# A change to a kernel

A Trainium2 kernel in Tile for eight cores. Each change is traced through the code before it is run; then its result is given, and at the end why.

## The inputs

From the reference program:

~~~python
kernel_name = 'mk_adaln_d1_jaxref_r8_92bda3'
~~~

The reference program's inputs, by name, type and shape, before any split over the cores:

~~~text
L0_attn_x: bfloat16 [4, 1024, 128]
L0_attn_Wq: bfloat16 [128, 128]
L0_attn_Wk: bfloat16 [128, 128]
L0_attn_Wv: bfloat16 [128, 128]
L0_attn_Wo: bfloat16 [128, 128]
L0_ffn_rw1: bfloat16 [128, 128]
L0_ffn_rb1: bfloat16 [128]
L0_ffn_rw2: bfloat16 [128, 8]
L0_ffn_rb2: bfloat16 [8]
L0_ffn_we1: bfloat16 [8, 128, 512]
L0_ffn_be1: bfloat16 [8, 512]
L0_ffn_we2: bfloat16 [8, 512, 128]
L0_ffn_be2: bfloat16 [8, 128]
L0_c: bfloat16 [4, 128]
L0_wmod: bfloat16 [128, 768]
~~~

## The kernel

This version passes the check below. Parts that the changes do not touch are left out, as marked.

~~~python
import math
from collections import deque
from contextlib import ExitStack
import numpy as np
import concourse.bass as bass
from concourse import mybir
F32 = mybir.dt.float32
F32R = mybir.dt.float32r
BF = mybir.dt.bfloat16
AF = mybir.ActivationFunctionType
OP = mybir.AluOpType
AX = mybir.AxisListType
PSUM = bass.MemoryType.PSUM
ET = mybir.EngineType
D = 128
NT = 8
NQ = 4
NH = 16
# ... lines 19 to 26 stand in the diff
def _rope_table():
    pos = np.arange(1024, dtype=np.float32)
    fr = np.exp(np.arange(0, HD, 2, dtype=np.float32) * np.float32(-math.log(10000.0) / HD)).astype(np.float32)
    ang = (pos[:, None] * fr[None, :]).astype(np.float32)
    return np.concatenate([np.cos(ang), -np.sin(ang)], axis=1).astype(np.float32)
def _const_table():
    t = np.zeros((128, 132), np.float32)
    t[:, 0:128] = np.eye(128)
    r = np.arange(128) // 32
    t[:, 128] = (r % 2 == 0)
    t[:, 129] = (r % 2 == 1)
    t[:, 130] = EPS
    t[:, 131] = -0.5
    return t
def kernel(tc, ins, outs):
    nc = tc.nc
    out = outs[0]
    x, c = ins["L0_attn_x"], ins["L0_c"]
    table = nc.inline_tensor(_rope_table(), name="rope_table")
    const_d = nc.inline_tensor(_const_table(), name="const_table")
    own0 = (nc.sync.partition_id() % 2) * 512
    own_t = (nc.gpsimd.partition_id() % 2) * 4
    with ExitStack() as es:
        cst = es.enter_context(tc.sbuf_pool(name="cst", bufs=1))
        wrk = es.enter_context(tc.sbuf_pool(name="wrk", bufs=2))
        pex = es.enter_context(tc.tile_pool(name="pex", bufs=3, space=PSUM))
        pmx = es.enter_context(tc.tile_pool(name="pmx", bufs=2, space=PSUM))
        pms = es.enter_context(tc.tile_pool(name="pms", bufs=1, space=PSUM))
        es.enter_context(tc.manual_schedule(engines={ET.PE, ET.DVE, ET.Activation, ET.Pool}))
        def ex1(shape=(128, 512), dt=F32):
            return pex.tile(list(shape), dt, tag="ex", name="ex")
        def mx2():
            return pmx.tile([128, 2, 512], F32, tag="mx", name="mx")
        def ms1(shape, dt=F32):
            return pms.tile(list(shape), dt, tag="ms", name="ms")
        def rows(t, n):
            return t.rearrange("(t p) d -> p t d", p=128)
        xt = cst.tile([128, NT, 128], BF, name="xt")
        wqkv = cst.tile([128, 3, 128], BF, name="wqkv")
        cb = cst.tile([128, 1], BF, name="cb")
        nc.scalar.dma_start(out=cb[:], in_=c[:, :].rearrange("o d -> d o"))
        nc.sync.dma_start(out=xt[:, 0:4, :], in_=rows(x[0, 0:512, :], 4))
        nc.sync.dma_start(out=xt[:, 4:8, :], in_=rows(x[0, 512:1024, :], 4))
        cf = cst.tile([128, 132], F32, name="cf")
        nc.gpsimd.dma_start(out=cf[:], in_=const_d[:, :])
        wmod = cst.tile([128, 768], BF, name="wmod")
        nc.gpsimd.dma_start(out=wmod[:], in_=ins["L0_wmod"][:, :])
        for i, n in enumerate(("L0_attn_Wk", "L0_attn_Wv", "L0_attn_Wq")):
            nc.sync.dma_start(out=wqkv[:, i, :], in_=ins[n][:, :])
        tab = cst.tile([128, NT, 8], F32, name="tab")
        tabq = cst.tile([128, NQ, 8], F32, name="tabq")
        nc.sync.dma_start(out=tab[:], in_=rows(table[:, :], 8))
        nc.sync.dma_start(out=tabq[:], in_=rows(table[bass.ds(own0, 512), :], 4))
        pack = cst.tile([128, 128], BF, name="pack")
        nc.vector.memset(pack[:], 0.0)
        xq = cst.tile([128, NQ, 128], BF, name="xq")
        nc.sync.dma_start(out=pack[0:32, :], in_=ins["L0_ffn_be1"][:, :].rearrange("e (b h) -> (e b) h", h=128))
        nc.sync.dma_start(out=pack[32:33, :], in_=ins["L0_ffn_rb1"][:].rearrange("(o d) -> o d", o=1))
        wo = cst.tile([128, 128], BF, name="wo")
        nc.sync.dma_start(out=wo[:], in_=ins["L0_attn_Wo"][:, :])
        rw1b = cst.tile([128, 128], BF, name="rw1b")
        nc.sync.dma_start(out=rw1b[:], in_=ins["L0_ffn_rw1"][:, :])
        rw2b = cst.tile([128, 8], BF, name="rw2b")
        nc.sync.dma_start(out=rw2b[:], in_=ins["L0_ffn_rw2"][:, :])
        rb2b = cst.tile([1, 8], BF, name="rb2b")
        nc.sync.dma_start(out=rb2b[:], in_=ins["L0_ffn_rb2"][:].rearrange("(o d) -> o d", o=1))
        be2b = cst.tile([1, NE, 128], BF, name="be2b")
        nc.sync.dma_start(out=be2b[:], in_=ins["L0_ffn_be2"][:, :].rearrange("(o e) d -> o e d", o=1))
        nc.sync.dma_start(out=xq[:], in_=rows(x[0, bass.ds(own0, 512), :], 4))
        we1 = cst.tile([128, NE, 512], BF, name="we1")
        we2 = cst.tile([128, NE, 4, 128], BF, name="we2")
        for e in range(0, NE, 4):
            nc.sync.dma_start(out=we2[:, e:e + 4], in_=ins["L0_ffn_we2"][e:e + 4].rearrange("e (b p) d -> p (e b) d", p=128).rearrange("p (e b) d -> p e b d", b=4))
        for e0 in (0, 4):
            nc.sync.dma_start(out=we1[:, e0:e0 + 4, :], in_=ins["L0_ffn_we1"][e0:e0 + 4].rearrange("e d h -> d e h"))
        idf, maskE, maskO, epsc, nhalf = cf[:, 0:128], cf[:, 128:129], cf[:, 129:130], cf[:, 130:131], cf[:, 131:132]
# ... lines 103 to 115 stand in the diff
        onesb = cst.tile([1, 2, 128], BF, name="onesb")
        nc.gpsimd.memset(onesb[:, 0, :], 2.0)
        nc.gpsimd.memset(onesb[:, 1, :], 1.0)
        idb = cst.tile([128, 128], BF, name="idb")
        sc = cst.tile([128, 2], F32, name="sc")
        sch = cst.tile([128, 2], BF, name="sch")
        nc.scalar.activation(sc[:, 0:1], cb[:], AF.Tanh, scale=0.5)
        nc.scalar.activation(warm[:, 0:1], warm[:, 1:2], AF.Sqrt)
        nc.vector.tensor_copy(idb[:], idf)
        nc.vector.tensor_scalar(sc[:, 0:1], sc[:, 0:1], 1.0, 0.5, OP.add, OP.mult)
        nc.vector.tensor_tensor(sc[:, 1:2], sc[:, 0:1], cb[:], OP.mult)
        st = cst.tile([128, NT, 6], F32, name="st")
        mv = cst.tile([128, NT, 2], F32, name="mv")
        rs = cst.tile([128, NT], F32, name="rs")
        def stats(t4):
            for t in range(4 * t4, 4 * t4 + 4):
                nc.vector.bn_stats(st[:, t, :], xt[:, t, :])
            for t in range(4 * t4, 4 * t4 + 4):
                nc.vector.bn_aggr(mv[:, t, :], st[:, t, :])
            nc.scalar.activation(rs[:, 4 * t4:4 * t4 + 4], mv[:, 4 * t4:4 * t4 + 4, 1], AF.Sqrt, bias=epsc)
        stats(0)
        nc.vector.tensor_copy(sch[:, 0:1], sc[:, 1:2])
        nc.vector.reciprocal(rs[:, 0:4], rs[:, 0:4])
        nc.vector.tensor_tensor(sch[:, 1:2], sc[:, 1:2], sch[:, 0:1], OP.subtract)
        mps = ms1([128, 6])
        mod = cst.tile([128, 6], F32, name="mod")
        sa, ca1, sb, cb1 = mod[:, 0:1], mod[:, 1:2], mod[:, 3:4], mod[:, 4:5]
        W = cst.tile([128, 256], F32R, name="W")
        hT = cst.tile([128, NT, 128], F32R, name="hT")
        def make_xh(t, eng=nc.vector):
            xh = wrk.tile([128, 128], F32, tag="xh", name="xh", bufs=8)
            eng.tensor_scalar(xh[:], xt[:, t, :], mv[:, t, 0:1], rs[:, t:t + 1], OP.subtract, OP.mult)
            return xh
        def transpose_h(t4, xhs):
            tp = ex1()
            for t in range(4):
                nc.tensor.transpose(tp[:, t * 128:(t + 1) * 128], xhs[t][:], idf)
            nc.scalar.activation(hT[:, 4 * t4:4 * t4 + 4, :].rearrange("p a b -> p (a b)"), tp[:], AF.Identity, bias=sa, scale=ca1)
# ... lines 154 to 156 left out
                nc.tensor.matmul(mps[:, m:m + 1], lhsT=wmod[:, m * 128:(m + 1) * 128], rhs=sch[:, k:k + 1], start=(k == 0), stop=(k == 1))
        wps = ex1([128, 3, 128], BF)
        for i in range(3):
            nc.tensor.transpose(wps[:, i, :], wqkv[:, i, :], idb[:])
        nc.scalar.copy(W[:, 0:64], wps[:, 0, 0::2])
        nc.scalar.copy(W[:, 64:192], wps[:, 1, :])
        nc.scalar.mul(W[:, 192:256], wps[:, 2, 0::2], 1.0 / math.sqrt(HD))
        nc.vector.tensor_copy(mod[:], mps[:])
        nc.vector.tensor_scalar(mod[:, 1:5:3], mod[:, 1:5:3], 1.0, None, OP.add)
        transpose_h(0, xh0)
        stats(1)
        nc.vector.reciprocal(rs[:, 4:8], rs[:, 4:8])
        xh1 = [make_xh(t, nc.gpsimd if t == 7 else nc.vector) for t in range(4, 8)]
        kr = cst.tile([128, NT, NH, 8], F32, name="kr")
        qr = cst.tile([128, NQ, NH, 8], F32, name="qr")
        def kv(t4):
            pr = mx2()
            prv = pr[:].rearrange("p a (t c) -> p (a t) c", t=2)
            for i in range(4):
                nc.tensor.matmul(prv[:, i, 0:192], lhsT=hT[:, 4 * t4 + i, :], rhs=W[:, 0:192], start=True, stop=True)
            return prv
        def rope(src, dst, tb, t0):
            s4 = slice(t0, t0 + 4)
# ... lines 180 to 185 stand in the diff
        def spin(n):
            for _ in range(n):
                nc.tensor.matmul(wm[:], lhsT=idb[:], rhs=xt[:, 0:4, :].rearrange("p t d -> p (t d)"), start=True, stop=True)
        p0 = kv(0)
        transpose_h(1, xh1)
# ... lines 191 to 196 stand in the diff
        spin(3)
        pq = ex1([128, 4, 64])
        for i in range(4):
# ... lines 200 to 209 stand in the diff
            if g == 0:
                vcopy(p1, 1)
            nc.scalar.copy(QN[:, g, :, :, 0:8], qr[:, :, hs, :])
            nc.gpsimd.tensor_copy(KN[:, g, :, :, 16:24], kr[:, :, hs, :])
            nc.gpsimd.tensor_copy(QN[:, g, :, :, 8:16], qr[:, :, hs, :])
        def split_b(g, eng):
# ... lines 216 to 250 stand in the diff
        gbcb, gbsb = gm[:, 4:5], gm[:, 5:6]
        woT = cst.tile([128, 128], BF, name="woT")
        wos = cst.tile([128, 128], BF, name="wos")
        rb1h = cst.tile([128, 1], F32, name="rb1h")
        rw1 = cst.tile([128, 128], F32, name="rw1")
        rw2 = cst.tile([128, 8], F32, name="rw2")
        rb2 = cst.tile([1, 8], F32, name="rb2")
        dg = cst.tile([128, 3, 128], F32, name="dg")
        GB = cst.tile([128, 3, 128], F32, name="GB")
        w2s = cst.tile([128, NE, 4, 128], BF, name="w2s")
        be2s = cst.tile([1, NE, 128], BF, name="be2s")
        be1T = pk[:, 0:32]
        rb1 = pk[:, 32:33]
        def gates():
            g2, m2 = gm[:, 0:2], mod[:, 2:6:3]
            nc.vector.tensor_scalar(gm[:, 2:4], m2, 0.0, 2.0, OP.is_ge, OP.mult)
            nc.vector.scalar_tensor_tensor(g2, m2, -1.0, m2, OP.mult, OP.max)
            nc.vector.tensor_scalar(g2, g2, 0.25, None, OP.max)
            nc.vector.scalar_tensor_tensor(g2, gm[:, 2:4], -1.0, g2, OP.add, OP.mult)
        def gates_pool():
            nc.gpsimd.tensor_tensor(gbcb, gb, cb1, OP.mult)
            nc.gpsimd.tensor_tensor(gbsb, gb, sb, OP.mult)
            nc.gpsimd.tensor_scalar(wos[:], wo[:], ga, None, OP.mult)
            for i, s in enumerate((gb, gbcb, gbsb)):
                nc.gpsimd.tensor_scalar(dg[:, i, :], idf, s, None, OP.mult)
            nc.gpsimd.tensor_copy(rw1[:], rw1b[:])
            nc.gpsimd.tensor_scalar(rw2[:], rw2b[:], 0.5, None, OP.mult)
            nc.gpsimd.tensor_copy(rb2[:], rb2b[:])
# ... lines 279 to 295 stand in the diff
                nc.gpsimd.tensor_tensor(be2s[:], be2b[:], GB[0:1, 0, :].unsqueeze(1).to_broadcast([1, NE, 128]), OP.mult)
        ctx = cst.tile([128, NQ, NH, 8], BF, name="ctx")
        x1 = cst.tile([128, NQ, 128], F32, name="x1")
        h2T = cst.tile([128, 512], F32, name="h2T")
        h2b = cst.tile([128, 512], BF, name="h2b")
        wts = cst.tile([128, NQ, 8], F32, name="wts")
        acc = cst.tile([128, NQ, 128], F32, name="acc")
        acc2 = cst.tile([128, NQ, 128], F32, name="acc2")
        fin = cst.tile([128, NQ, 128], BF, name="fin")
# ... lines 305 to 317 stand in the diff
            def s2():
                ap_ = ps()
                nc.tensor.matmul(ap_, lhsT=idb[:], rhs=xq[:, qt, :], start=True, stop=False)
# ... lines 321 to 327 stand in the diff
                nc.vector.bn_stats(st2[:, 0:6], d["x1"])
                nc.vector.bn_aggr(st2[:, 6:8], st2[:, 0:6])
                r2 = wrk.tile([128, 2], F32, tag="r2", name="r2")
                nc.gpsimd.tensor_scalar(r2[:, 0:1], st2[:, 7:8], EPS, None, OP.add)
                nc.gpsimd.tensor_tensor(r2[:, 1:2], r2[:, 0:1], nhalf, OP.pow)
                if tail:
                    nc.vector.tensor_copy(x1[:, qt, :], d["x1"])
                d["st2"], d["r2"] = st2, r2
            def s3a():
                d["xh2"] = wrk.tile([128, 128], F32, tag="xh2", name="xh2")
                nc.vector.tensor_scalar(d["xh2"][:], x1[:, qt, :], d["st2"][:, 6:7], d["r2"][:, 1:2], OP.subtract, OP.mult)
            def s3():
                hp = ps()
                nc.tensor.transpose(hp, d["xh2"][:], idf)
                if tail:
# ... lines 343 to 349 stand in the diff
                nc.gpsimd.tensor_tensor(acc[:, qt, :], x1[:, qt, :], GB[:, 2, :], OP.add)
                nc.gpsimd.tensor_tensor(acc[:, qt, :], acc[:, qt, :], t1[:], OP.add)
            def s4():
                zp = ps()
                nc.tensor.matmul(zp, lhsT=rw1[:], rhs=h2T[:, q0:q0 + 128], start=True, stop=True)
# ... lines 355 to 364 stand in the diff
                nc.vector.scalar_tensor_tensor(d["sz"][:], d["th"][:], 1.0, d["zb"][:], OP.add, OP.mult)
            def s5():
                lp = ps()[:, 0:8]
                nc.tensor.matmul(lp, lhsT=d["sz"][:], rhs=rw2[:], start=True, stop=False)
                nc.tensor.matmul(lp, lhsT=ones[0:1, :], rhs=rb2[:], start=False, stop=True)
                d["lg"] = wrk.tile([128, 8], F32, tag="lg", name="lg")
                cp_(d["lg"][:], lp)
            def s6():
                lg = d["lg"]
                tm = wrk.tile([128, 10], F32, tag="tm", name="tm")
                nc.vector.max(tm[:, 0:8], lg[:])
                nc.vector.tensor_scalar(tm[:, 8:9], tm[:, 0:1], tm[:, 1:2], -0.5, OP.add, OP.mult)
                d["tm"] = tm
            def s6b():
# ... lines 379 to 385 stand in the diff
        def down(hS, hsl, qt, e4, parts=1, pool=ex1):
            d = {}
            def mm(e_lo, e_hi):
# ... lines 389 to 395 stand in the diff
                        nc.tensor.matmul(dn[:, ei, :], lhsT=hS[:, 4 * e4 + ei, b, hsl], rhs=w2s[:, 4 * e4 + ei, b, :], start=False, stop=(b == 3), skip_group_check=True)
            def comb():
                dn = d["dn"]
                for ei in range(4):
                    e = 4 * e4 + ei
                    w = wts[:, qt, e:e + 1]
                    if e == 1:
                        nc.vector.tensor_scalar(acc2[:, qt, :], dn[:, ei, :], w, None, OP.mult)
                    else:
                        a = (acc, acc2)[e % 2][:, qt, :]
                        nc.vector.scalar_tensor_tensor(a, dn[:, ei, :], w, a, OP.mult, OP.add)
                if e4 == 1:
                    nc.vector.tensor_tensor(fin[:, qt, :], acc[:, qt, :], acc2[:, qt, :], OP.add)
            r = [lambda a=a: mm(a, a + 4 // parts) for a in range(0, 4, 4 // parts)]
            r.append(comb)
            return r
        every = cst.tile([128, NQ, 8, 128], BF, name="every")
        ov = out[:, :, :].rearrange("b (r t p) d -> p t (b r) d", p=128, t=4)
        def gather(q0, n):
            for qt in range(q0, q0 + n):
                with tc.collective(replica_groups=[list(range(8))], shared_outs=[every[:, qt]], sems=1) as cc:
                    (recv,) = cc.sems
                    cc.remote_dma_broadcast_einops(every[:, qt], fin[:, qt, :], remote_sem=recv, repeat="R p f -> S p R f")
# ... lines 419 to 503 stand in the diff
            if part != 1:
                nc.tensor.matmul(dst, lhsT=pack[:], rhs=idb[:, 4 * e:4 * e + 4].unsqueeze(2).to_broadcast([128, 4, 128]), start=True, stop=False, skip_group_check=True)
            if part != 0:
                for b in range(4):
                    nc.tensor.matmul(dst[:, b * 128:(b + 1) * 128], lhsT=we1[:, e, b * 128:(b + 1) * 128], rhs=h2b[:, q0:q0 + 128], start=False, stop=(b == 3), skip_group_check=True)
# ... lines 509 to 625 stand in the diff
        store(2, nc.sync)
        store(3, nc.scalar)
~~~

## The check

Each version is built for the chip and then run in the instruction-level simulator with its race detector on. The run must end, and the outputs must be finite and agree with the reference within bounds. A version can fail by a data race, a semaphore race, a deadlock, NaN or inf, wrong values, a read of memory that it has not written, or a refusal by the build. The simulator fills memory that was never written with NaN and refuses most reads of bytes that still belong to an earlier tile. Tile gives a tile its slot at its first write; tiles of one tag take their slots in the order in which the code first writes them, while other ready work may be reordered; a deadlock over slots is found when the kernel is built. The race detector takes semaphore waits and drains, with what follows from them, as order. Queue order serves between TensorE's matmuls and transposes, except in the row-tile case below; on another engine it does not order a compute instruction's write after an earlier compute instruction's read, whatever the distance. It also counts as data races, when nothing orders them, two engines on one PSUM bank and 32-partition quadrant, reads included; two matmuls from different row tiles of one tiling mode into one bank and quadrant; and two Pool instructions in which different Q7 cores both read or both write the same 16 partitions, the cores being counted from each operand's start partition. A wait on an engine's compute instruction covers its earlier compute instructions. Most reads of SBUF or PSUM bytes last written under another tensor's name are refused, padding included.

## Change 1, to the kernel above

~~~diff
--- before.py
+++ after.py
@@ -19,8 +19,9 @@
 HD = 8
 NE = 8
 EPS = 1e-5
-ORDER = (0, 2, 1, 3)
-LEAD = 5
+SHIFT = 64.0
+NB = 64
+PVD = 2
 def input_shard_spec():
     b = ("core_a", "core_b")
     return {"L0_attn_x": (b, None, None), "L0_c": (b, None)}
@@ -103,13 +104,16 @@
         V = cst.tile([128, NT, NH, 9], BF, name="V")
         KN = cst.tile([128, 4, NT, 4, 32], BF, name="KN")
         QN = cst.tile([128, 4, NQ, 4, 32], BF, name="QN")
+        KCN = cst.tile([128, 4, 2, 4, 32], BF, name="KCN")
         warm = cst.tile([128, 2], F32, name="warm")
         nc.vector.memset(warm[:], 1.0)
         nc.scalar.activation(warm[:, 0:1], warm[:, 1:2], AF.Exp)
         for g in range(4):
-            nc.vector.memset(KN[:, g, :, :, 24:32], 0.0)
-            nc.vector.memset(KN[:, g, :, :, 24:25], -1.0)
-            nc.vector.memset(QN[:, g, :, :, 24:32], 0.0)
+            nc.gpsimd.memset(KN[:, g, :, :, 24:32], 0.0)
+            nc.gpsimd.memset(KN[:, g, :, :, 24:27], -1.0)
+            nc.gpsimd.memset(QN[:, g, :, :, 24:32], 0.0)
+            nc.gpsimd.memset(QN[:, g, :, :, 26:27], SHIFT)
+            nc.gpsimd.memset(KCN[:, g], 0.0)
         nc.vector.memset(V[:, :, :, 8:9], 1.0)
         ones = cst.tile([128, 128], F32, name="ones")
         nc.gpsimd.memset(ones[:], 1.0)
@@ -180,6 +184,14 @@
             for o in (0, 4):
                 cs = tb[:, s4, o:o + 4].unsqueeze(2).to_broadcast([128, 4, NH, 4])
                 nc.vector.tensor_tensor(dst[:, s4, :, o:o + 4], src.rearrange("p t (h i) -> p t h i", i=4), cs, OP.mult)
+        ksq = cst.tile([128, NT, 64], F32, name="ksq")
+        n2 = cst.tile([128, NT, NH], F32, name="n2")
+        nmax = cst.tile([128, NH], F32, name="nmax")
+        msk = cst.tile([128, NT, NH], F32, name="msk")
+        def knorm(prv, t4):
+            s4 = slice(4 * t4, 4 * t4 + 4)
+            nc.scalar.activation(ksq[:, s4, :], prv[:, :, 0:64], AF.Square)
+            nc.vector.tensor_reduce(n2[:, s4, :].rearrange("p t h -> p (t h)"), ksq[:, s4, :].rearrange("p t (h i) -> p (t h) i", i=4), AX.X, OP.add)
         def vcopy(prv, t4):
             nc.scalar.copy(V[:, 4 * t4:4 * t4 + 4, :, 0:8], prv[:, :, 64:192].rearrange("p t (h i) -> p t h i", i=8))
         wm = ms1([128, 512])
@@ -191,6 +203,7 @@
         vcopy(p0, 0)
         nc.scalar.activation(warm[:, 0:1], warm[:, 1:2], AF.Exp)
         rope(p0[:, :, 0:64], kr, tab, 0)
+        knorm(p0, 0)
         hQ = cst.tile([128, NQ, 128], F32R, name="hQ")
         nc.gpsimd.tensor_copy(hQ[:], hT[:, bass.ds(own_t, 4), :])
         p1 = kv(1)
@@ -200,10 +213,17 @@
             nc.tensor.matmul(pq[:, i, :], lhsT=hQ[:, i, :], rhs=W[:, 192:256], start=True, stop=True)
         spin(3)
         rope(p1[:, :, 0:64], kr, tab, 4)
+        knorm(p1, 1)
         rope(pq[:], qr, tabq, 0)
+        nc.vector.tensor_reduce(nmax[:], n2[:].rearrange("p t h -> p h t"), AX.X, OP.max)
+        nc.vector.tensor_tensor(msk[:], n2[:], nmax[:].unsqueeze(1).to_broadcast([128, NT, NH]), OP.is_equal)
         KT = cst.tile([128, 4, 1024], BF, name="KT")
-        QE = cst.tile([128, 4, 512], BF, name="QE")
-        QO = cst.tile([128, 4, 512], BF, name="QO")
+        KCT = cst.tile([128, 4, 2, 128], BF, name="KCT")
+        QT0 = cst.tile([128, 4, 512], BF, name="QT0")
+        QM = cst.tile([128, 16, 2, 128], BF, name="QM")
+        mask2 = cst.tile([128, 2, 128], F32, name="mask2")
+        nc.gpsimd.tensor_scalar(mask2[:, 0, :], ones[:], maskE, None, OP.mult)
+        nc.gpsimd.tensor_scalar(mask2[:, 1, :], ones[:], maskO, None, OP.mult)
         def split_a(g):
             hs = slice(4 * g, 4 * g + 4)
             nc.scalar.copy(KN[:, g, :, :, 0:8], kr[:, :, hs, :])
@@ -216,35 +236,58 @@
             hs = slice(4 * g, 4 * g + 4)
             eng.tensor_tensor(KN[:, g, :, :, 8:16], kr[:, :, hs, :], KN[:, g, :, :, 0:8], OP.subtract)
             eng.tensor_tensor(QN[:, g, :, :, 16:24], qr[:, :, hs, :], QN[:, g, :, :, 0:8], OP.subtract)
+        def cand(g):
+            hs = slice(4 * g, 4 * g + 4)
+            kc = wrk.tile([128, NT, 4, 8], F32, tag="kc", name="kc")
+            nc.vector.tensor_tensor(kc[:], kr[:, :, hs, :], msk[:, :, hs].unsqueeze(3).to_broadcast([128, NT, 4, 8]), OP.mult)
+            with nc.allow_low_precision(reason="one term of the eight is not zero"):
+              for par in range(2):
+                nc.vector.tensor_reduce(KCN[:, g, par, par::2, 0:8], kc[:, :, par::2, :].rearrange("p t h i -> p h i t"), AX.X, OP.add)
+        def trans_c(g):
+            kp = ex1([128, 2, 128], BF)
+            for par in range(2):
+                nc.tensor.transpose(kp[:, par, :], KCN[:, g, par].rearrange("p h r -> p (h r)"), idb[:])
+            nc.vector.tensor_copy(KCT[:, g], kp[:])
         def trans_q(g):
             qp = ex1([128, NQ, 128], BF)
             for t in range(NQ):
                 nc.tensor.transpose(qp[:, t, :], QN[:, g, t].rearrange("p h r -> p (h r)"), idb[:])
-            if g == 0:
-                nc.vector.tensor_scalar(QE[:, g, :], qp[:].rearrange("p t k -> p (t k)"), maskE, None, OP.mult)
-                nc.vector.tensor_scalar(QO[:, g, :], qp[:].rearrange("p t k -> p (t k)"), maskO, None, OP.mult)
-            else:
-                nc.scalar.mul(QE[:, g, :], qp[:].rearrange("p t k -> p (t k)"), maskE)
-                nc.scalar.mul(QO[:, g, :], qp[:].rearrange("p t k -> p (t k)"), maskO)
+            nc.vector.tensor_copy(QT0[:, g, :], qp[:].rearrange("p t k -> p (t k)"))
         def trans_k(g):
             if g == 0:
                 for a in range(2):
                     kp = ex1([128, 4, 128], BF)
                     for t in range(4):
                         nc.tensor.transpose(kp[:, t, :], KN[:, g, 4 * a + t].rearrange("p h r -> p (h r)"), idb[:])
-                    (nc.vector.tensor_copy, nc.scalar.copy)[a](KT[:, g, 512 * a:512 * a + 512], kp[:].rearrange("p t k -> p (t k)"))
+                    nc.scalar.copy(KT[:, g, 512 * a:512 * a + 512], kp[:].rearrange("p t k -> p (t k)"))
                 return
             kp = ex1([128, NT, 128], BF)
             for t in range(NT):
                 nc.tensor.transpose(kp[:, t, :], KN[:, g, t].rearrange("p h r -> p (h r)"), idb[:])
-            nc.scalar.copy(KT[:, g, :], kp[:].rearrange("p t k -> p (t k)"))
+            nc.vector.tensor_copy(KT[:, g, :], kp[:].rearrange("p t k -> p (t k)"))
+        def est_a(u):
+            qt, g = divmod(u, 4)
+            e = ex1([128, 2, 2, 128])
+            for a in range(2):
+                r = slice(64 * a, 64 * a + 64)
+                nc.tensor.matmul(e[:, a].rearrange("p b k -> p (b k)"), lhsT=QT0[r, g, qt * 128:(qt + 1) * 128], rhs=KCT[r, g].rearrange("p b k -> p (b k)"), start=True, stop=True)
+            nc.vector.tensor_reduce(QN[:, g, qt, :, 24], e[:].rearrange("p a b k -> p (a b) k"), AX.X, OP.max)
+        def est_b(u):
+            qt, g = divmod(u, 4)
+            qp = ex1([128, 128], BF)
+            nc.tensor.transpose(qp[:], QN[:, g, qt].rearrange("p h r -> p (h r)"), idb[:])
+            nc.vector.tensor_tensor(QM[:, u], qp[:].unsqueeze(1).to_broadcast([128, 2, 128]), mask2[:], OP.mult)
         split_a(0)
         split_b(0, nc.vector)
+        cand(0)
+        trans_q(0)
+        trans_c(0)
+        est_a(0)
         trans_k(0)
-        trans_q(0)
-        spin(2)
+        est_b(0)
         split_a(1)
         split_b(1, nc.gpsimd)
+        cand(1)
         pk = cst.tile([128, 33], F32, name="pk")
         gm = cst.tile([128, 6], F32, name="gm")
         ga, gb = gm[:, 0:1], gm[:, 1:2]
@@ -279,17 +322,17 @@
         def pk_t():
             pkp = ex1([128, 33], BF)
             nc.tensor.transpose(pkp[:], pack[0:33, :], idb[0:33, 0:33])
-            nc.scalar.copy(pk[:], pkp[:])
+            nc.vector.tensor_copy(pk[:], pkp[:])
             nc.gpsimd.tensor_scalar(rb1h[:], rb1, 0.5, None, OP.mult)
             nc.gpsimd.memset(pack[32:33, :], 0.0)
         def wo_t():
             wop = ex1([128, 128], BF)
             nc.tensor.transpose(wop[:], wos[:], idb[:])
-            nc.scalar.copy(woT[:], wop[:])
+            nc.vector.tensor_copy(woT[:], wop[:])
         def gb_rows():
             gp = ex1([128, 384])
             nc.tensor.matmul(gp[:], lhsT=ones[:], rhs=dg[:].rearrange("p a b -> p (a b)"), start=True, stop=True)
-            nc.scalar.copy(GB[:].rearrange("p a b -> p (a b)"), gp[:])
+            nc.vector.tensor_copy(GB[:].rearrange("p a b -> p (a b)"), gp[:])
         def w2_scale(e):
             nc.gpsimd.tensor_tensor(w2s[:, e], we2[:, e], GB[:, 0, :].unsqueeze(1).to_broadcast([128, 4, 128]), OP.mult)
             if e == NE - 1:
@@ -305,13 +348,12 @@
         def post(qt, tail=False):
             q0 = qt * 128
             d = {}
-            veng = nc.vector if tail else nc.scalar
             def ps(dt=F32):
-                return (ms1 if tail else ex1)([128, 128])[:]
+                return ex1([128, 128])[:]
             def cp_(dst, src):
-                (nc.vector.tensor_copy if tail else nc.scalar.copy)(dst, src)
+                nc.vector.tensor_copy(dst, src)
             def s1():
-                cp = (ms1 if tail else ex1)([128, 128], BF)[:]
+                cp = ex1([128, 128], BF)[:]
                 nc.tensor.transpose(cp, ctx[:, qt].rearrange("p h i -> p (h i)"), idb[:])
                 d["cT"] = wrk.tile([128, 128], BF, tag="cT", name="cT")
                 cp_(d["cT"][:], cp)
@@ -321,7 +363,7 @@
                 nc.tensor.matmul(ap_, lhsT=d["cT"][:], rhs=woT[:], start=False, stop=True)
                 d["x1"] = ap_
                 if not tail:
-                    nc.scalar.copy(x1[:, qt, :], ap_)
+                    nc.vector.tensor_copy(x1[:, qt, :], ap_)
                     d["x1"] = x1[:, qt, :]
             def s2b():
                 st2 = wrk.tile([128, 8], F32, tag="st2", name="st2")
@@ -343,7 +385,7 @@
                     nc.scalar.activation(h2b[:, q0:q0 + 128], hp, AF.Identity, bias=sb, scale=cb1)
                     nc.vector.tensor_scalar(h2T[:, q0:q0 + 128], hp, cb1, sb, OP.mult, OP.add)
                 else:
-                    nc.scalar.activation(h2T[:, q0:q0 + 128], hp, AF.Identity, bias=sb, scale=cb1)
+                    nc.vector.tensor_scalar(h2T[:, q0:q0 + 128], hp, cb1, sb, OP.mult, OP.add)
                     nc.gpsimd.tensor_copy(h2b[:, q0:q0 + 128], h2T[:, q0:q0 + 128])
                 t1 = wrk.tile([128, 128], F32, tag="t1", name="t1")
                 nc.gpsimd.tensor_tensor(t1[:], d["xh2"][:], GB[:, 1, :], OP.mult)
@@ -355,10 +397,7 @@
                 th = wrk.tile([128, 128], F32, tag="th", name="th")
                 nc.scalar.activation(th[:], zp, AF.Tanh, bias=rb1h[:], scale=0.5)
                 zb = wrk.tile([128, 128], F32, tag="zb", name="zb")
-                if tail:
-                    nc.vector.tensor_scalar(zb[:], zp, rb1, None, OP.add)
-                else:
-                    nc.scalar.activation(zb[:], zp, AF.Identity, bias=rb1)
+                nc.vector.tensor_scalar(zb[:], zp, rb1, None, OP.add)
                 d["th"], d["zb"] = th, zb
             def s5a():
                 d["sz"] = wrk.tile([128, 128], F32, tag="sz", name="sz")
@@ -379,7 +418,7 @@
                 d["ew"] = wrk.tile([128, 8], F32, tag="ew", name="ew")
                 nc.scalar.activation(d["ew"][:], d["lg"][:], AF.Tanh, bias=d["tm"][:, 8:9])
                 d["em"] = wrk.tile([128, 8], F32, tag="em", name="em")
-                nc.vector.tensor_scalar(d["em"][:], d["lg"][:], d["tm"][:, 1:2], 0.25 if qt < 2 else 0.5, OP.is_ge, OP.mult)
+                nc.vector.tensor_scalar(d["em"][:], d["lg"][:], d["tm"][:, 1:2], 0.25, OP.is_ge, OP.mult)
             def s7():
                 nc.vector.scalar_tensor_tensor(wts[:, qt, :], d["ew"][:], 1.0, d["em"][:], OP.add, OP.mult)
             return [s1, s2, s2b, s3a, s3, s4, s5a, s5, s6, s6b, s7]
@@ -389,7 +428,7 @@
                 if e_lo == 0:
                     d["dn"] = pool([128, 4, 128])
                     dn = d["dn"]
-                    nc.tensor.matmul(dn[:].rearrange("p e d -> p (e d)"), lhsT=onesb[:, qt // 2, :], rhs=be2s[:, 4 * e4:4 * e4 + 4, :].rearrange("p e d -> p (e d)"), start=True, stop=False, skip_group_check=True)
+                    nc.tensor.matmul(dn[:].rearrange("p e d -> p (e d)"), lhsT=onesb[:, 0, :], rhs=be2s[:, 4 * e4:4 * e4 + 4, :].rearrange("p e d -> p (e d)"), start=True, stop=False, skip_group_check=True)
                 dn = d["dn"]
                 for ei in range(e_lo, e_hi):
                     for b in range(4):
@@ -419,85 +458,85 @@
                     cc.wait_inc(recv, 16, acquire=[every[:, qt]])
         def store(qt, eng):
             eng.dma_start(out=ov[:, qt], in_=every[:, qt])
-        heads = [(u, j) for u in range(16) for j in ORDER]
-        mrow = cst.tile([128, 64], BF, name="mrow")
-        sst = {"blk": 0, "mx": None}
-        def s_step():
-            i = sst["blk"]
-            if i >= 128:
-                return
-            sst["blk"] += 1
-            h, hf = divmod(i, 2)
-            u, j = heads[h]
+        ctb = ms1([128, 512])
+        rlall = cst.tile([128, 64], F32, name="rlall")
+        Ps = {}
+        def t_block(i):
+            u, kb = divmod(i, 4)
+            g = u % 4
+            mx = mx2()
+            for k in range(2):
+                for a in range(2):
+                    r = slice(64 * a, 64 * a + 64)
+                    k0 = (2 * kb + k) * 128
+                    nc.tensor.matmul(mx[:, a, 256 * k:256 * k + 256], lhsT=KT[r, g, k0:k0 + 128], rhs=QM[r, u].rearrange("p b q -> p (b q)"), start=True, stop=True)
+            P = wrk.tile([128, 2, 2, 2, 128], BF, tag="P", name="P", bufs=6)
+            nc.scalar.activation(P[:].rearrange("p a k b q -> p (a k b q)"), mx[:].rearrange("p a t -> p (a t)"), AF.Exp)
+            Ps[i] = P
+        def pv(i):
+            u, kb = divmod(i, 4)
             qt, g = divmod(u, 4)
-            if hf == 0:
-                sst["mx"] = mx2()
-            mx = sst["mx"]
-            r = slice(64 * (j // 2), 64 * (j // 2) + 64)
-            Q = QE if j % 2 == 0 else QO
-            nc.tensor.matmul(mx[:, hf, :], lhsT=Q[r, g, qt * 128:(qt + 1) * 128], rhs=KT[r, g, hf * 512:(hf + 1) * 512], start=True, stop=True)
-            if hf == 1:
-                nc.vector.tensor_reduce(mrow[:, h:h + 1], mx[:].rearrange("p a k -> p (a k)"), AX.X, OP.max)
-                row = 32 * j + 24
-                nc.sync.dma_start(out=Q[row:row + 1, g, qt * 128:(qt + 1) * 128], in_=mrow[:, h:h + 1])
-        Ps = {}
-        cts = {}
-        def keep_warm(dst, start):
-            nc.tensor.matmul(dst, lhsT=idb[:], rhs=KT[:, 0, 0:448], start=start, stop=True, skip_group_check=True)
-        def t_mm(dst, h, hf, kt):
-            u, j = heads[h]
+            c0 = 36 * (u % 2)
+            ct = ctb[:, c0:c0 + 36].rearrange("p (a b) -> p a b", a=4)
+            nc.tensor.matmul(ctb[:, 72:512], lhsT=idb[:], rhs=KT[:, 0, 0:440], start=True, stop=True, skip_group_check=True)
+            P = Ps.pop(i)
+            for k in range(2):
+                for j in range(4):
+                    a, b = divmod(j, 2)
+                    nc.tensor.matmul(ct[:, j, :], lhsT=P[:, a, k, b, :], rhs=V[:, 2 * kb + k, 4 * g + j, :], start=(kb == 0 and k == 0 and j == 0), stop=(kb == 3 and k == 1), skip_group_check=True)
+            if kb == 3:
+                rl = rlall[:, 4 * u:4 * u + 4]
+                nc.vector.reciprocal(rl, ct[:, :, 8])
+                nc.vector.tensor_tensor(ctx[:, qt, 4 * g:4 * g + 4, :], ct[:, :, 0:8], rl.unsqueeze(2).to_broadcast([128, 4, 8]), OP.mult)
+        flag = cst.tile([1, 1], mybir.dt.int32, name="flag")
+        def check():
+            lo = wrk.tile([128, 4], F32, tag="lo", name="lo")
+            nc.vector.tensor_reduce(lo[:, 0:1], rlall[:], AX.X, OP.min)
+            nc.vector.tensor_reduce(lo[:, 1:2], rlall[:], AX.X, OP.max)
+            nc.vector.tensor_scalar(lo[:, 2:3], lo[:, 0:1], 1e-30, None, OP.is_lt)
+            nc.vector.scalar_tensor_tensor(lo[:, 3:4], lo[:, 1:2], 1e29, lo[:, 2:3], OP.is_gt, OP.add)
+            fp = ex1([1, 1])
+            nc.tensor.matmul(fp[:], lhsT=lo[:, 3:4], rhs=ones[:, 0:1], start=True, stop=True)
+            nc.vector.tensor_scalar(flag[:], fp[:], 0.5, None, OP.is_gt)
+        def true_max(u):
             qt, g = divmod(u, 4)
-            r = slice(64 * (j // 2), 64 * (j // 2) + 64)
-            Q = QE if j % 2 == 0 else QO
-            k0 = (4 * hf + kt) * 128
-            nc.tensor.matmul(dst, lhsT=KT[r, g, k0:k0 + 128], rhs=Q[r, g, qt * 128:(qt + 1) * 128], start=True, stop=True)
-        def t_step(i):
-            h, hf = divmod(i, 2)
-            ex = ex1([128, 4, 128])
-            for kt in range(4):
-                t_mm(ex[:, kt, :], h, hf, kt)
-            P = wrk.tile([128, 4, 128], BF, tag="P", name="P", bufs=14)
-            nc.scalar.activation(P[:].rearrange("p t q -> p (t q)"), ex[:].rearrange("p t q -> p (t q)"), AF.Exp)
-            Ps[i] = P[:]
-        def t_pair(h, hf):
-            ex = mx2()
-            exv = ex[:].rearrange("p a (t q) -> p a t q", q=128)
-            for kt in range(4):
-                for a in range(2):
-                    t_mm(exv[:, a, kt, :], h + a, hf, kt)
-            P = wrk.tile([128, 2, 4, 128], BF, tag="P2", name="P2", bufs=8)
-            nc.scalar.activation(P[:].rearrange("p a t q -> p (a t q)"), ex[:].rearrange("p a t -> p (a t)"), AF.Exp)
-            for a in range(2):
-                Ps[2 * (h + a) + hf] = P[:, a]
-        def pv(i0):
-            u = i0 // 8
-            qt, g = divmod(u, 4)
-            if i0 % 8 == 0:
-                cts[u] = ms1([128, 512])
-            ct = cts[u][:, 0:36].rearrange("p (a b) -> p a b", a=4)
-            keep_warm(cts[u][:, 64:512], i0 % 8 == 0)
-            for i in range(i0, i0 + 4):
-                h, hf = divmod(i, 2)
-                j = heads[h][1]
-                P = Ps.pop(i)
-                for kt in range(4):
-                    nc.tensor.matmul(ct[:, j, :], lhsT=P[:, kt, :], rhs=V[:, 4 * hf + kt, 4 * g + j, :], start=(i % 8 == 0 and kt == 0), stop=(hf == 1 and kt == 3), skip_group_check=True)
-            if i0 % 8 == 4:
-                rl = wrk.tile([128, 4], F32, tag="rl", name="rl")
-                nc.vector.reciprocal(rl[:], ct[:, :, 8])
-                nc.vector.tensor_tensor(ctx[:, qt, 4 * g:4 * g + 4, :], ct[:, :, 0:8], rl[:].unsqueeze(2).to_broadcast([128, 4, 8]), OP.mult)
+            for j in range(4):
+                a, b = divmod(j, 2)
+                r = slice(64 * a, 64 * a + 64)
+                mx = mx2()
+                for hf in range(2):
+                    nc.tensor.matmul(mx[:, hf, :], lhsT=QM[r, u, b, :], rhs=KT[r, g, hf * 512:(hf + 1) * 512], start=True, stop=True)
+                nc.vector.tensor_reduce(QN[:, g, qt, j, 25:26], mx[:].rearrange("p a k -> p (a k)"), AX.X, OP.max)
+            est_b(u)
         gates()
-        lead = {2: lambda: trans_k(1), 4: lambda: trans_q(1), 5: lambda: (split_a(2), split_b(2, nc.gpsimd)),
-                8: lambda: trans_k(2), 9: lambda: trans_q(2)}
-        for k in range(2 * LEAD):
-            s_step()
-            if k in lead:
-                lead[k]()
         def nop():
             pass
         bg = deque()
-        fg = deque([lambda: (split_a(3), split_b(3, nc.gpsimd), gates_pool()), nop, pk_t, nop, lambda: trans_k(3), lambda: trans_q(3), nop, nop, nop, nop, nop, nop, gb_rows, wo_t]
-                   + [lambda e=e: w2_scale(e) for e in range(NE)])
+        def prep(g):
+            split_a(g)
+            split_b(g, nc.gpsimd)
+            cand(g)
+        plan = {}
+        def at(i, *fs):
+            plan.setdefault(i, []).extend(fs)
+        at(0, lambda: trans_q(1), lambda: trans_c(1), lambda: prep(2))
+        at(1, lambda: est_a(1), lambda: trans_k(1))
+        at(2, lambda: est_b(1), lambda: prep(3))
+        at(3, lambda: trans_q(2), lambda: trans_c(2))
+        at(4, lambda: est_a(2), lambda: trans_k(2))
+        at(5, lambda: est_b(2))
+        at(6, lambda: trans_q(3), lambda: trans_c(3))
+        at(7, lambda: est_a(3))
+        at(8, lambda: trans_k(3))
+        at(9, lambda: est_b(3), gates_pool)
+        for u in range(4, 16):
+            at(4 * u - 7, lambda u=u: est_a(u))
+            at(4 * u - 5, lambda u=u: est_b(u))
+        at(10, pk_t)
+        at(12, gb_rows)
+        at(14, wo_t)
+        for e in range(NE):
+            at(16 + e, lambda e=e: w2_scale(e))
         hS1 = {qt: cst.tile([128, NE, 4, 128], BF, name="hS%d" % qt) for qt in range(NQ)}
         def up_mm(dst, qt, e, part=2):
             q0 = qt * 128
@@ -509,117 +548,68 @@
         def up(qt, e):
             ex = ex1()
             up_mm(ex[:], qt, e)
-            nc.scalar.activation(hS1[qt][:, e].rearrange("p b t -> p (b t)"), ex[:], AF.Silu)
-        def up_mid(qt, e):
-            ex = ex1()
-            up_mm(ex[:], qt, e)
             th = wrk.tile([128, 512], F32, tag="uth", name="uth", bufs=3)
             nc.scalar.activation(th[:], ex[:], AF.Tanh, scale=0.5)
-            dst = hS1[qt][:, e].rearrange("p b t -> p (b t)")
-            if e % 2:
-                nc.vector.scalar_tensor_tensor(dst, th[:], 1.0, ex[:], OP.add, OP.mult)
-            else:
-                xs = wrk.tile([128, 512], F32, tag="uxs", name="uxs", bufs=3)
-                nc.scalar.copy(xs[:], ex[:])
-                nc.gpsimd.tensor_tensor(th[:], th[:], xs[:], OP.mult)
-                nc.gpsimd.tensor_tensor(dst, th[:], xs[:], OP.add)
-        def moe_mid(qt):
-            d0, d1 = (down(hS1[qt], slice(0, 128), qt, k, 2) for k in range(2))
-            u = [lambda e=e: up_mid(qt, e) for e in range(NE)]
-            return u[0:5] + d0 + u[5:] + [nop] + d1 + [lambda: gather(qt, 1)]
-        NS = 128
-        pvd = 6
-        next_pv = 0
+            nc.vector.scalar_tensor_tensor(hS1[qt][:, e].rearrange("p b t -> p (b t)"), th[:], 1.0, ex[:], OP.add, OP.mult)
+        def moe(qt, parts=2):
+            d0, d1 = (down(hS1[qt], slice(0, 128), qt, k, parts) for k in range(2))
+            u = [lambda e=e: up(qt, e) for e in range(NE)]
+            return u[0:5] + d0 + u[5:] + d1
         mq = deque()
-        late = False
-        i = 0
-        def run_bg(n=1):
-            for _ in range(n):
-                if bg:
-                    st_ = bg.popleft()
-                    if st_:
-                        st_()
-        def run_pv():
-            nonlocal next_pv
-            pv(next_pv)
-            next_pv += 4
-            if next_pv % 32 == 0 and next_pv < NS:
-                q_ = next_pv // 32 - 1
-                p_ = post(q_)
-                bg.extend([None] + p_[0:3] + [None] + p_[3:] + [lambda: mq.extend(moe_mid(q_)) if q_ < 2 else None])
-        while i < NS:
-            if sst["blk"] >= 128 and i % 4 == 0:
-                if not late:
-                    late = True
-                for hf in range(2):
-                    t_pair(i // 2, hf)
-                    if next_pv <= i - 4:
-                        run_pv()
-                    if mq:
-                        mq.popleft()()
-                    run_bg()
-                i += 4
-                continue
-            s_step()
-            t_step(i)
-            if i - pvd >= next_pv + 3:
-                run_pv()
-                if mq:
-                    mq.popleft()()
-            elif fg and i < 40:
-                fg.popleft()()
-            elif i % 2 == 0:
-                run_bg()
-            i += 1
+        def run_bg():
+            if bg:
+                f = bg.popleft()
+                if f:
+                    f()
+        def after(i):
+            pv(i)
+            if i % 16 == 15 and i < NB - 1:
+                qt = i // 16
+                p_ = post(qt)
+                bg.extend([None] + p_[0:3] + [None] + p_[3:] + [lambda: mq.extend(moe(qt))])
+        for i in range(NB):
+            t_block(i)
+            if i >= PVD:
+                after(i - PVD)
+            for f in plan.get(i, ()):
+                f()
+            run_bg()
+            if mq:
+                mq.popleft()()
+        for i in range(NB - PVD, NB):
+            after(i)
         while bg:
             run_bg()
-        def dn1(qt, e4):
-            for f in down(hS1[qt], slice(0, 128), qt, e4):
-                f()
-        while next_pv < NS - 4:
-            run_pv()
+        p3 = post(3, True)
+        for f in p3:
+            f()
+            if mq:
+                mq.popleft()()
+        check()
+        m3 = moe(3, 1)
+        for f in m3[0:5] + m3[7:10]:
+            if mq:
+                mq.popleft()()
+            f()
         while mq:
             mq.popleft()()
-        up(2, 0)
-        up(2, 1)
-        run_pv()
-        s1, s2, s2b, s3a, s3, s4, s5a, s5, s6, s6b, s7 = post(3, True)
-        up(2, 2)
-        s1()
-        up(2, 3)
-        s2()
-        s2b()
-        up(2, 4)
-        pre = [mx2(), mx2()]
-        for e in range(2):
-            up_mm(pre[0][:, e, :], 3, e, 0)
-        s3a()
-        s3()
-        up(2, 5)
-        for e in range(2):
-            up_mm(pre[1][:, e, :], 3, 2 + e, 0)
-        up(2, 6)
-        up(2, 7)
-        s4()
-        for k in range(2):
-            for e in range(2):
-                up_mm(pre[k][:, e, :], 3, 2 * k + e, 1)
-            nc.scalar.activation(hS1[3][:, 2 * k:2 * k + 2].rearrange("p e b t -> p (e b t)"), pre[k][:].rearrange("p a t -> p (a t)"), AF.Silu)
-            if k == 0:
-                s5a()
-        s5()
-        s6()
-        up(3, 4)
-        s6b()
-        s7()
-        up(3, 5)
-        dn1(2, 0)
-        up(3, 6)
-        up(3, 7)
-        dn1(2, 1)
-        gather(2, 1)
-        dn1(3, 0)
-        dn1(3, 1)
+        bad = nc.values_load(flag[0:1, 0:1], engines=(ET.PE, ET.DVE, ET.Activation, ET.Pool), min_val=0, max_val=1)
+        with tc.If(bad > 0):
+            for u in range(16):
+                true_max(u)
+            for i in range(NB):
+                t_block(i)
+                pv(i)
+            for qt in range(NQ):
+                for f in post(qt):
+                    f()
+                m = moe(qt, 1)
+                for f in m if qt < 3 else m[0:5] + m[7:10]:
+                    f()
+        for qt in range(3):
+            gather(qt, 1)
+        for f in m3[5:7] + m3[10:12]:
+            f()
         gather(3, 1)
         store(0, nc.sync)
         store(1, nc.sync)
~~~

### Trace

1. The diff in order.
- Constants: ORDER and LEAD go; SHIFT, NB=64, PVD=2 come.
- Memsets of KN and QN move to Pool; KN columns 24:27 become -1, QN column 26 becomes 64, and a new KCN is zeroed.
- ksq, n2, nmax, msk and `knorm` are added: Square on ScalarE, reduce on VectorE.
- QE/QO give way to KCT, QT0, QM and mask2.
- `cand`, `trans_c`, `est_a` and `est_b` are added with tag "ex" (three one-bank slots); spin(2) goes.
- Several evacuations move from ScalarE to VectorE.
- `post` always uses tag "ex"; the gate factor is 0.25 everywhere and the onesb row is 0.
- `t_block`, `pv`, `check` and `true_max` replace the score steps; `ctb` is one lasting "ms" tile.
- `plan` sets the schedule; the tail gains `values_load`, `tc.If`, and reordered gathers.

2. PSUM space. pex takes 3 banks, pmx 2×2 and pms 1, which makes 8 as before. `ctb` is first written in `pv(0)`, after the last `spin(3)` on `wm`, so the single "ms" slot turns over mps, wm, ctb. No later `ms1` call remains, so `ctb` may hold its slot to the end. This closes.

3. SBUF. Per partition, P (14×1 KiB), P2 (8×2 KiB), uxs (6 KiB) and QE/QO (8 KiB) leave: 44 KiB. QM is 16·2·128·2 = 8 KiB, QT0 4, P 6×1 KiB = 6 (2·2·2·128 bf16 is 2 KiB, so this figure needs correcting).

4. Correction: P is 2 KiB by 6 bufs, 12 KiB. With QM 8, QT0 4, KCN 2, KCT 2, ksq 2, kc 2, mask2 1 and small tiles, about 34 KiB arrive. The total shrinks.

5. Who writes the new buffers before they are read? KCN is zeroed for each g by `nc.gpsimd.memset(KCN[:, g], 0.0)`, then `cand` fills `KCN[:, g, par, par::2, 0:8]`, shape [128,2,8], from the input [128,2,8,8]; shapes agree. The add into bf16 stands under `allow_low_precision`. mask2 comes from `ones`, set earlier on Pool. QM[u] comes from `est_b(u)`: u=0 before the loop, u=1 at trip 2 (first use trip 4), u=2 at trip 5 (use 8), u=3 at trip 9 (use 12), u=4 at trip 11 (use 16), u=15 at trip 55 (use 60). Each precedes its `t_block`.

6. `t_block` row tiles. For a=0 the operands lie on partitions 0..63, for a=1 on 64..127, so the two matmuls are in two row tiles. The output is `mx[:, a, 256 * k:256 * k + 256]`; mx is [128,2,512] F32, so a=0 is the first bank and a=1 the second. For k=0 and k=1 the same row tile returns to the same bank. No bank gets both row tiles within one tile, and a slot's reuse follows the Exp's read. Closed.

7. `est_a` row tiles. The tile is `e = ex1([128, 2, 2, 128])`, F32: 2·2·128 = 512 words, 2 KiB, exactly one bank. Trip a=0: r = 0:64, lhsT `QT0[0:64, g, ...]`, rhs `KCT[0:64, g]`, output `e[:, 0]`, words 0..255. Trip a=1: r = 64:128, output `e[:, 1]`, words 256..511 of the same bank, on all 128 partitions. Does anything order the second after the first? Neither reads what the other writes, the columns are disjoint, and no other engine's instruction stands between them. Both are TensorE, so only queue order is left. The Trainium skill's PSUM page says different row tiles may not access one bank at the same time and that software must synchronise them; collisions there raise an error or give silently wrong sums. The check names this pair: two matmuls from different row tiles of one tiling mode into one bank and quadrant, queue order not serving. Disjoint columns do not help, because the rule is per bank × quadrant. The first instance is `est_a(0)`, before the main loop; it recurs for all 16 u.

8. Does the old code carry this pattern? The removed `s_step` wrote with one j per tile, and `t_pair` put its two heads in separate banks by `exv[:, a, kt, :]`. The one-bank mix is new.

9. `pv` written-bits. Each call issues `nc.tensor.matmul(ctb[:, 72:512], ..., start=True, ...)`. The PSUM page says `first_mm` clears the bits over the whole 2 KiB bank for the quadrants written, so columns 0..71 are cleared too. pv(0), u=0, kb=0: clear, then j=0 clears again and overwrites; k=1 accumulates. pv(1), kb=1: the warm matmul clears the bank; the first matmul at k=0, j=0 has start=False, finds its bit clear and overwrites the sum from kb=0. The same for kb=2 and kb=3. After pv(3), ct holds only key tiles 6 and 7. The removed code passed `i0 % 8 == 0` as the start flag, so its second call did not clear. Numerator and denominator both come from the last 256 keys, giving wrong attention. It is certain.

10. Scaling of the experts. `up` now yields (tanh+1)·x, twice SiLU, for every qt; em 0.25 and `onesb[:, 0, :]` = 2.0 match that. Consistent.

11. `check` and the If. rlall's 64 columns are all written by the 16 final pv calls before `check()`. The flag is int32, written from a [1,1] PSUM result. In `m3`, indices 0:5 and 7:10 are the ups, and 5:7 and 10:12 the downs, which run after the If. "ex" slots: at most dn, the tail's `ap_` and one working tile are live, three. No slot cycle shows.

12. Weighing. Two faults stand: the unordered pair of row tiles in one bank in `est_a`, met before the first block, and the cleared partial sums in `pv`. The first is on every schedule, since PE runs in program order with the pair adjacent, and is met earlier. The forecast is a data race on the bank of `e`, with wrong values behind it.

Verdict before the run: it fails with a data race (chance of passing: 3 in 100).

### Result

The version failed with a data race.

~~~text
concourse.bass_interp.WorkerRaceCondition: Worker process crashed during simulation: 1 (exit code 1), 2 (exit code 1), 3 (exit code 1), 4 (exit code 1), 5 (exit code 1), 6 (exit code 1), 7 (exit code 1), 8 (exit code 1)
Worker 1 raised bass_rust.PsumBankConflict: PSUM bank conflict (core 0): PE WRITE(ex_345) and the earlier PE WRITE(ex_345) both use PSUM bank 0, partitions 0-31, and nothing orders them: the earlier instruction is PE instruction #76 and engine PE is only synchronized with PE instructions through #74. PSUM collision: two Tensor Engine matmuls from different row tiles (stationary operands at SBUF partitions 0 and 64, tiling mode 64x128) write the same PSUM bank quadrant (partitions 0-127 and 0-127) without ordering. The PE array runs different row tiles of one tiling mode concurrently; on trn2 t [cut]
Prior Instruction I-346 :  PE Matmult wait:S[DVE_88]>=52 out=[dt.float32@ex_345_set:[[512, 128], [1, 256]]] in=[dt.bfloat16@KCT_318_set:[[1024, 64], [1, 256]], dt.bfloat16@QT0_319_set:[[2048, 64], [1, 128]]] start_tensor_calc=True stop_tensor_calc=True tile_size=(64, 128) tile_position=(0, 0) ldweights=False  layer=timed_kernel
Current Instruction I-347 :  PE Matmult out=[dt.float32@ex_345_set+256:[[512, 128], [1, 256]]] in=[dt.bfloat16@KCT_318_set+65536:[[1024, 64], [1, 256]], dt.bfloat16@QT0_319_set+131072:[[2048, 64], [1, 128]]] start_tensor_calc=True stop_tensor_calc=True tile_size=(64, 128) tile_position=(64, 0) ldweights=False  update:S[PE_88]+=2 layer=timed_kernel
Prior Instruction Traceback:
File "kernel.py", line 285, in kernel
est_a(0)
File "kernel.py", line 273, in est_a
nc.tensor.matmul(e[:, a].rearrange("p b k -> p (b k)"), lhsT=QT0[r, g, qt * 128:(qt + 1) * 128], rhs=KCT[r, g].rearrange("p b k -> p (b k)"), start=True, stop=True)
~~~

## Trying a fix

Step 7: I-346 and I-347 write ex_345 at word offsets 0 and 256, PSUM bank 0, from row tiles at partitions 0 and 64. Each needs its own bank, as `mx2()` offers. Step 9's slip in `pv` needs a warm matmul that clears only at `kb == 0`.

~~~diff
--- before.py
+++ after.py
@@ -268,9 +268,9 @@
         def est_a(u):
             qt, g = divmod(u, 4)
-            e = ex1([128, 2, 2, 128])
+            e = mx2()
             for a in range(2):
                 r = slice(64 * a, 64 * a + 64)
-                nc.tensor.matmul(e[:, a].rearrange("p b k -> p (b k)"), lhsT=QT0[r, g, qt * 128:(qt + 1) * 128], rhs=KCT[r, g].rearrange("p b k -> p (b k)"), start=True, stop=True)
-            nc.vector.tensor_reduce(QN[:, g, qt, :, 24], e[:].rearrange("p a b k -> p (a b) k"), AX.X, OP.max)
+                nc.tensor.matmul(e[:, a, 0:256], lhsT=QT0[r, g, qt * 128:(qt + 1) * 128], rhs=KCT[r, g].rearrange("p b k -> p (b k)"), start=True, stop=True)
+            nc.vector.tensor_reduce(QN[:, g, qt, :, 24].rearrange("p (a b) -> p a b", a=2), e[:, :, 0:256].rearrange("p a (b k) -> p a b k", b=2), AX.X, OP.max)
         def est_b(u):
             qt, g = divmod(u, 4)
@@ -479,5 +479,5 @@
             c0 = 36 * (u % 2)
             ct = ctb[:, c0:c0 + 36].rearrange("p (a b) -> p a b", a=4)
-            nc.tensor.matmul(ctb[:, 72:512], lhsT=idb[:], rhs=KT[:, 0, 0:440], start=True, stop=True, skip_group_check=True)
+            nc.tensor.matmul(ctb[:, 72:512], lhsT=idb[:], rhs=KT[:, 0, 0:440], start=(kb == 0), stop=True, skip_group_check=True)
             P = Ps.pop(i)
             for k in range(2):
~~~

Each row tile of `est_a` now has its own bank, and the reduce still takes head 2a+b. PSUM stays at 8 banks; each `mx` tile is read before the next is requested, so no slot cycle arises. The sums in `ctb` now survive all four `kb` calls, while the warm columns accumulate finite, unread values. In the new `tc.If` arm and the estimate's accuracy a hidden second fault remains quite possible. Chance of passing: 60 in 100.

The patched version passed the check.

The run confirms that both edits together pass; neither was tested alone, and the patched version was not run on a chip. The patch cures the fault: the row tiles write different banks and may still run side by side. "Each needs its own bank" is too strong, since a wait between the pair, or a single row tile, would also serve. It gives up `est_a`'s use of the three "ex" slots; it now competes with `t_block` for the two "mx" slots.

## Why change 1 failed

The rule that decides the case is in the Trainium skill's page on PSUM, and in the message: matmuls from different row tiles may not access one bank × quadrant at once, and software has to keep them apart. The old lines were protected because `t_pair` gave its two heads separate banks and `s_step` wrote one head per tile.

A chip would meet this fault. The PSUM page measured two row tiles writing one bank × quadrant as error 1004 at four or more fp32 columns per matmul; here there are 256.

The trace in hindsight. The forecast was right: the version failed with the data race. Step 7 decided it: its bank, word ranges, row tiles and first instance hold.

Step 3 is false: "P 6×1 KiB = 6"; step 4 corrects it to 12 KiB. Step 1 is false where it puts `cand` among the functions with tag "ex": its one tile, `kc`, is a `wrk` tile in SBUF with tag "kc".

Step 9's second fault, the cleared bits in `pv`, was not reached by the failing run, so its wrong values were never seen in a run. By the PSUM page's rule it stands in the failing code. The patched version does not have it: the warm matmul has `start=(kb == 0)`.

To carry over. When a matmul is split over partition slices 0:64 and 64:128, check that the two outputs lie in different PSUM banks or quadrants, or that a wait or an explicit drain orders the two matmuls; disjoint columns of one bank do not separate row tiles. When a filler matmul shares a bank and quadrant with open sums, check that its `start` is never set while one of those sums is still open.
